# A change to a kernel

A Trainium2 kernel in raw Bass. Each change is traced through the code before it is run; then its result is given, and at the end why.

## The inputs

From the reference program:

~~~python
kernel_name = 'mk_seq_preln_d1_jaxref_r8_09df77'
_drawn_inputs = setup_inputs
def setup_inputs(seed: int=0):
    np.random.seed(seed)
    _w = jnp.asarray
    def _L0_attn_setup():
        import jax, jax.numpy as jnp
        import numpy as np
        HIDDEN = 512
        HEADS = 32
        D_K = HIDDEN // HEADS
        key = jax.random.key(seed)
        ks = jax.random.split(key, 5)
        scale = 1.0 / np.sqrt(HIDDEN)
        x = jax.random.normal(ks[0], (2, 256, HIDDEN), dtype=jnp.float32)
        w_q = jax.random.uniform(ks[1], (HIDDEN, HIDDEN), jnp.float32, -scale, scale)
        w_k = jax.random.uniform(ks[2], (HIDDEN, HIDDEN), jnp.float32, -scale, scale)
        w_v = jax.random.uniform(ks[3], (HIDDEN, HIDDEN), jnp.float32, -scale, scale)
        w_o = jax.random.uniform(ks[4], (HIDDEN, HIDDEN), jnp.float32, -scale, scale)
        return {'x': x, 'w_q': w_q, 'w_k': w_k, 'w_v': w_v, 'w_o': w_o}
    _L0_attn_in = _L0_attn_setup()
    def _L0_ffn_setup():
        import jax, jax.numpy as jnp
        import numpy as np
        import math
        SQRT7 = math.sqrt(7.0)
        EPS = 1e-05
        def int4_quant(x):
            beta = jnp.mean(jnp.abs(x), axis=-1, keepdims=True)
            x_q = jnp.clip(jnp.round(x * SQRT7 / (beta + EPS)), -8, 7)
            return x_q * (beta * SQRT7) / SQRT7
        def int8_quant(x):
            gamma = jnp.max(jnp.abs(x), axis=-1, keepdims=True)
            x_q = jnp.clip(jnp.round(x * 127.0 / (gamma + EPS)), -128, 127)
            return x_q * gamma / 127.0
        def bitlinear(x, w, scale):
            w_mean = jnp.mean(jnp.abs(w))
            w_q = jnp.clip(jnp.round(w / (w_mean + EPS)), -1.0, 1.0)
            w_eff = w_q * w_mean * scale
            return jnp.einsum('...i,oi->...o', x, w_eff)
        key = jax.random.key(seed)
        ks = jax.random.split(key, 4)
        H, I = (512, 1376)
        B, S = (2, 256)
        x = jax.random.normal(ks[0], (B, S, H), dtype=jnp.float32)
        w_gate = jax.random.uniform(ks[1], (I, H), jnp.float32, -1.0, 1.0) / np.sqrt(H)
        w_up = jax.random.uniform(ks[2], (I, H), jnp.float32, -1.0, 1.0) / np.sqrt(H)
        w_down = jax.random.uniform(ks[3], (H, I), jnp.float32, -1.0, 1.0) / np.sqrt(I)
        ones = jnp.ones((1,), jnp.float32)
        return {'x': x, 'w_gate': w_gate, 'w_up': w_up, 'w_down': w_down, 's_gate': ones, 's_up': ones, 's_down': ones}
    _L0_ffn_in = _L0_ffn_setup()
    _d = {'L0_attn_x': _L0_attn_in['x'], 'L0_attn_w_q': _L0_attn_in['w_q'], 'L0_attn_w_k': _L0_attn_in['w_k'], 'L0_attn_w_v': _L0_attn_in['w_v'], 'L0_attn_w_o': _L0_attn_in['w_o'], 'L0_ffn_w_gate': _L0_ffn_in['w_gate'], 'L0_ffn_w_up': _L0_ffn_in['w_up'], 'L0_ffn_w_down': _L0_ffn_in['w_down'], 'L0_ffn_s_gate': _L0_ffn_in['s_gate'], 'L0_ffn_s_up': _L0_ffn_in['s_up'], 'L0_ffn_s_down': _L0_ffn_in['s_down']}
    _x0 = _d['L0_attn_x']
    _d['L0_attn_x'] = jax.random.normal(jax.random.fold_in(jax.random.key(seed), 1), (2, 1024, 512), dtype=_x0.dtype)
    del _x0
    return _d
def setup_inputs(seed=0):
    import zlib
    import numpy as np
    out = dict(_drawn_inputs(seed))
    spreads = {}
    factors = {}
    for name, (base, spread) in spreads.items():
        noise = np.random.default_rng([zlib.crc32(name.encode()), seed]).standard_normal(out[name].shape)
        drawn = base * np.exp(spread * noise) if base else spread * noise
        out[name] = jnp.asarray(drawn.astype(out[name].dtype))
    for name, factor in factors.items():
        out[name] = (out[name] * factor).astype(out[name].dtype)
    return out
~~~

## The kernel

This version passes the check below. Parts that the changes do not touch are left out, as marked.

~~~python
from contextlib import ExitStack
import numpy as np
import concourse.bass as bass
from concourse import mybir
ALU = mybir.AluOpType
ACT = mybir.ActivationFunctionType
AX = mybir.AxisListType
F32 = mybir.dt.float32
BF16 = mybir.dt.bfloat16
FP16 = mybir.dt.float16
I32 = mybir.dt.int32
I16 = mybir.dt.int16
P = 128
BATCH, SEQ, HID = 2, 1024, 512
HEADS, DK = 32, 16
INTER = 1376
# ... lines 17 to 24 left out
BT = SEQ // P
KT = HID // P
SH = P // DK
SUPERS = BATCH * HEADS // SH
SPB = HEADS // SH
GH = 4
HALF = 512
KEYT = SEQ // P
STEPS = 4 * KEYT
EARLY_TRANSPOSES = {4: 8, 5: 10, 6: 12, 7: 14}
AHEAD = 16
SIDE = 64
PAIRS = SH // 2
ROWS = 3 * DK
AUG = ROWS + 2
AUX_HIGH, AUX_LOW = 32768.0, 8.0
HALF_RANGE = 32768.0
# ... lines 42 to 49 stand in the diff
WEIGHT_SUMS = (14, 19, 24)
WEIGHT_MEANS = (16, 21, 26)
WEIGHT_ROUNDS = (17, 22, 27)
JOBS = 4 * SUPERS
UNITS = 4 * SUPERS
UNIT_ITEMS = 32
SUP_ITEMS = 4 * UNIT_ITEMS
JOBS_AHEAD = 6
S_BANKS, T_BANK, T_BANKS, AV_BANK, JOB_BANK = 3, 3, 3, 6, 7
# ... lines 59 to 62 left out
CHUNKS = ((0, 512), (512, 512), (1024, INTER - 1024))
NCH = len(CHUNKS)
WCOL = KT * INTER
DCOL = IT * HID
XRING = 8
TAIL = 16
def build(nc, x, wqT, wkT, wvT, woT, wgT, wuT, wdT, s_gate, s_up, s_down, out):
    ctx = ExitStack()
    with ctx:
        def sb(name, shape, dt):
            return ctx.enter_context(nc.sbuf_tensor(name, shape, dt))
        def sem(name):
            return ctx.enter_context(nc.semaphore(name))
        parts_d = nc.dram_tensor("parts_d", [SUPERS, 2, SH, 2, DK, SEQ], FP16, kind="Internal").ap()
        att_d = nc.dram_tensor("att_d", [BATCH, 2 * DK, SH, SPB, SEQ], F32, kind="Internal").ap()
        rden_d = nc.dram_tensor("rden_d", [BATCH, SH, SPB, SEQ], F32, kind="Internal").ap()
        XV = sb("XV", [P, 4, 4096], F32)
        QK = sb("QK", [P, 2, PAIRS, 2, SEQ], FP16)
        PB = sb("PB", [P, 3, GH, HALF], F32)
        spl = sb("spl", [P, 2, 3, HALF], FP16)
        qk32 = sb("qk32", [P, 2, HALF], F32)
        Vg = sb("Vg", [P, 2, KEYT, GH, 32], F32)
        wqk = sb("wqk", [P, 2, 2, KT, HID], FP16)
        wo = sb("wo", [P, KT, HID], F32)
        OS = sb("OS", [P, 2, HALF], F32)
        tg = sb("tg", [P, KT, INTER], BF16)
        tu = sb("tu", [P, KT, INTER], BF16)
        td = sb("td", [P, IT, HID], BF16)
# ... lines 91 to 93 left out
        ones = sb("ones", [P, P], F32)
# ... lines 95 to 103 left out
        nmT = sb("nmT", [2 * GH, 2, HALF], FP16)
# ... lines 105 to 112 left out
        wtot = sb("wtot", [P, 3], F32)
        wmean = sb("wmean", [P, 3], F32)
# ... lines 115 to 130 left out
        def xin(t):
            if t < 4:
                return PB[:, 0, t]
            if t < BT:
                return XV[:, 3, (t - 4) * HID:(t - 3) * HID]
            return XV[:, 2, (t - BT) * HID:(t - BT + 1) * HID]
        xnr = PB[:, 1]
        tern = [tg[:, :, :].rearrange("p k n -> p (k n)"), tu[:, :, :].rearrange("p k n -> p (k n)"),
                td[:, :, :].rearrange("p k n -> p (k n)")]
        QUARTERS = (INTER, INTER, DCOL // 4)
        DQ = DCOL // 4
# ... lines 142 to 147 left out
        num = [XV[:, 1, :].rearrange("p (g t) -> p g t", g=SPB), XV[:, 2, :].rearrange("p (g t) -> p g t", g=SPB)]
        rdn = QK[:, :, :, :, :].rearrange("p s q h t -> p (s q h t)").bitcast(F32).rearrange(
            "p (b g t) -> p b g t", b=BATCH, g=SPB)
        den = qk32[:, :, 0:256]
        xh = XV[:, 0, 0:1024].rearrange("p (s n) -> p s n", s=2)
        att = XV[:, 0, 1024:2048].rearrange("p (s g t) -> p s g t", s=2, g=SPB)
        junk = XV[:, 0, 2048:2560]
        hin = XV[:, 3, 0:2 * INTER].rearrange("p (s n) -> p s n", s=2)
        rel = XV[:, 3, 2 * INTER:2 * INTER + 1024].rearrange("p (s n) -> p s n", s=2)
        xr = wqk[:, :, :, :, :].rearrange("p a b k n -> p (a b k n)").bitcast(F32).rearrange("p (t n) -> p t n", t=XRING)
        outt = PB[:, 1, 0:2]
# ... lines 159 to 161 left out
        xqT = vgb[:, 1024:2048].rearrange("p (s k t) -> p s k t", s=2, k=KT)
        qiT = PB[:, 2].rearrange("p h n -> p (h n)").bitcast(BF16)[:, 0:2 * IT * P].rearrange(
            "p (s k t) -> p s k t", s=2, k=IT)
        wraw = [t[:, :, :].rearrange("p k n -> p (k n)").bitcast(F32)[:, 0:KT * HID].rearrange("p (k n) -> p k n", k=KT)
                for t in (td, tu)] + [wo[:, :, :]]
        wv = PB[:, 2].rearrange("p h n -> p (h n)").bitcast(FP16).rearrange("p (a k n) -> p a k n", a=2, k=KT)
        wpart = [wqk[:, 0], wqk[:, 1], wv]
        xparts = [XV[:, b, :].bitcast(FP16).rearrange("p (a k t) -> p a k t", a=2, k=KT) for b in range(BATCH)]
        crow = OS[0:1, :, :].bitcast(FP16).rearrange("p r n -> p (r n)").rearrange("p (r n) -> p r n", r=2)
        ps = ctx.enter_context(nc.psum_tensor("ps", [P, 8, 512], F32))
        x_in = [sem(f"x_in{r}") for r in range(TILES)]
        s_in, wo_in = sem("s_in"), sem("wo_in")
        raw_in = [[sem(f"raw_in{w}_{h}") for h in range(2)] for w in range(3)]
        consts, ident_ok, id_zero = sem("consts"), sem("ident_ok"), sem("id_zero")
        bn_step, stats, var_ok, rs_ready = sem("bn_step"), sem("stats"), sem("var_ok"), sem("rs_ready")
        xn_ready, xt_psum, xt_copy = sem("xn_ready"), sem("xt_psum"), sem("xt_copy")
        v_psum, v_copy = sem("v_psum"), sem("v_copy")
        w_abs, w_tot, w_psum, w_fac, w_step = sem("w_abs"), sem("w_tot"), sem("w_psum"), sem("w_fac"), sem("w_step")
# ... lines 180 to 185 stand in the diff
        wn_in, wn_sum, wn_psum, wn_tot = [sem(f"wn_in{w}") for w in range(3)], sem("wn_sum"), sem("wn_psum"), sem("wn_tot")
        wn_pow, wn_step, wn_scale, es_ready = sem("wn_pow"), sem("wn_step"), sem("wn_scale"), sem("es_ready")
        w_high, w_low, xl_ready, v_back = sem("w_high"), sem("w_low"), sem("xl_ready"), sem("v_back")
        vg_ready, vg_ones = sem("vg_ready"), sem("vg_ones")
        s_psum, s_used = sem("s_psum"), sem("s_used")
        nm_ready, nm_step, nm_parts = sem("nm_ready"), sem("nm_step"), sem("nm_parts")
        rows_psum, rows_used = sem("rows_psum"), sem("rows_used")
        nm_in = [sem(f"nm_in{r}") for r in range(2)]
        st_psum, probs, av_done = sem("st_psum"), sem("probs"), sem("av_done")
        os_copy, os_out = sem("os_copy"), [sem(f"os_out{r}") for r in range(2)]
        den_in = [sem(f"den_in{b}") for b in range(2)]
        num_in = [sem(f"num_in{b}") for b in range(2)]
        rdn_in = [sem(f"rdn_in{b}") for b in range(2)]
        den_rec, rden_out = sem("den_rec"), sem("rden_out")
        xr_in = [sem(f"xr_in{r}") for r in range(XRING)]
        att_ready, o_psum, x2_ready, f_stats = sem("att_ready"), sem("o_psum"), sem("x2_ready"), sem("f_stats")
        f_bn, f_var, f_rs, xh_ready, x_abs = sem("f_bn"), sem("f_var"), sem("f_rs"), sem("xh_ready"), sem("x_abs")
        q_step, xq_ready, xq_psum, xq_copy = sem("q_step"), sem("xq_ready"), sem("xq_psum"), sem("xq_copy")
        g_psum, u_psum, rel_ready, sq_ready = sem("g_psum"), sem("u_psum"), sem("rel_ready"), sem("sq_ready")
        h_ready, hm_step, hs_ready, y_ready = sem("h_ready"), sem("hm_step"), sem("hs_ready"), sem("y_ready")
        hmx_ready, hw_ready, agu_ready, gu_step, magic_set = (sem("hmx_ready"), sem("hw_ready"), sem("agu_ready"),
                                                              sem("gu_step"), sem("magic_set"))
        qt_psum, qt_copy, d_psum, o_ready = sem("qt_psum"), sem("qt_copy"), sem("d_psum"), sem("o_ready")
        out_done = [sem(f"out_done{r}") for r in range(4)]
        scal_ok, down_zero, waits_carried = sem("scal_ok"), sem("down_zero"), sem("waits_carried")
# ... lines 211 to 214 left out
        def first(n, limit):
            return isinstance(n, int) and n < limit
        def step_items(step):
            found = []
            for j in range(4):
                n = (step + AHEAD) * 4 + j
                found.append((n // SUP_ITEMS, n % SUP_ITEMS // UNIT_ITEMS, n % UNIT_ITEMS))
            return found
# ... lines 223 to 229 stand in the diff
            return tile_place(at - 1, ROWS_AT, 3) + 1
        def rows_bank(at):
            return JOB_BANK if at == 0 else tile_bank_of(rows_place(at))
        def tile_bank_of(place):
            return T_BANK + place % T_BANKS
        def job_of(n):
            return n // 4, 1 - n % 4 // 2, n % 2
        def job_bank(n):
            return AV_BANK + (n + 1) % 2 if n < JOBS_AHEAD else JOB_BANK
        def job_in(unit):
            n = unit + JOBS_AHEAD
            return n if 0 <= unit and n < JOBS else None
        def tile_bank(t):
            return t % 4 if t < BT else 6 + t % 2
        def pe_tile_transpose(pe, t):
            pe.wait_ge(xn_ready, t + 1)
            back = 4 if t < BT else 2
            if t == BT:
                pe.wait_ge(job_copy, JOBS_AHEAD)
            elif t >= back:
                pe.wait_ge(xt_copy, t - back + 1)
                pe.wait_ge(xl_ready, t - back + 1)
            for k in range(KT):
                last = nc.tensor.transpose(ps[:, tile_bank(t), k * P:(k + 1) * P], xnr[:, t % 4, k * P:(k + 1) * P], ident[:])
            last.then_inc(xt_psum, 1)
        PRODUCTS = ((0, 0), (0, 1), (1, 0))
        def pe_tile_values(pe, t, k):
            if k == 0:
                if t == 0:
                    pe.wait_ge(w_low, 3)
                    pe.wait_ge(scal_ok, 1)
                if t in (0, 4, 8, 12):
                    pe.wait_ge(xt_copy, t + 4)
                    pe.wait_ge(xl_ready, t + 4)
                if t >= 2:
                    pe.wait_ge(v_copy, t - 1)
            for m, (a, b) in enumerate(PRODUCTS):
                last = nc.tensor.matmul(ps[:, 4 + t % 2, :], xparts[t // BT][:, a, k, t % BT * P:(t % BT + 1) * P],
# ... lines 268 to 293 stand in the diff
                    pe.wait_ge(xl_ready, 4 + 4 * half)
                    if n >= 2:
                        pe.wait_ge(job_copy, n - 1)
            group = sup % SPB
            last = nc.tensor.matmul(ps[:, job_bank(n), :], wqk[:, qk, a, k, group * P:(group + 1) * P],
# ... lines 299 to 304 stand in the diff
            set_, half = unit // 2, unit % 2
            at = item_at(sup, unit, k)
            if k == 0:
                if unit == 0:
                    pe.wait_ge(k_stack, sup * 64 + 64)
                if unit < 2:
                    pe.wait_ge(q_stack[half], sup * 64 + 64)
# ... lines 312 to 316 left out
            rows = slice(side * SIDE, side * SIDE + ROWS)
            nc.tensor.matmul(ps[:, at % S_BANKS, :],
                             QK[rows, sup % 2, 2 * set_ + p, 0, half * HALF + qt * P:half * HALF + (qt + 1) * P],
                             QK[rows, sup % 2, 2 * set_ + p, 1, kh * HALF:(kh + 1) * HALF],
                             start=True, stop=True).then_inc(s_psum, 1)
        def pe_tile_free(pe, place):
            taken = place - T_BANKS
            if taken < 0:
                return
            at, k = taken // UNIT_TILES, taken % UNIT_TILES
# ... lines 327 to 332 stand in the diff
            pe.wait_ge(nm_parts, unit + 1)
            if unit == 0:
                pe.wait_ge(xt_copy, TILES)
                pe.wait_ge(xl_ready, TILES)
            else:
                pe_tile_free(pe, rows_place(unit))
            dst = ps[0:2 * GH, rows_bank(unit), :].bitcast(FP16)
            for qt in range(4):
                last = nc.tensor.transpose(dst[:, qt * P:(qt + 1) * P],
                                           nmb[:, qt, :, :, :].rearrange("p s a h -> p (s a h)"), identh[:])
            last.then_inc(rows_psum, 1)
# ... lines 344 to 350 stand in the diff
                if sup == 0 and unit == 0:
                    pe.wait_ge(aux_in, 128)
                    pe.wait_ge(v_copy, TILES)
            pe_tile_free(pe, place)
            rows = slice(side * SIDE, side * SIDE + AUG)
            nc.tensor.matmul(ps[:, tile_bank_of(place), :],
                             QK[rows, sup % 2, 2 * set_ + p, 1, kt * P:(kt + 1) * P],
                             QK[rows, sup % 2, 2 * set_ + p, 0, half * HALF:(half + 1) * HALF],
                             start=True, stop=True).then_inc(st_psum, 1)
        def pe_av(pe, sup, step):
            unit, kt = step // KEYT, step % KEYT
            set_, at = unit // 2, sup * 4 + unit
            pe.wait_ge(probs, sup * 4 * STEPS + (4 * step + 4))
            if kt == 0:
# ... lines 365 to 368 left out
            for h in range(GH):
                last = nc.tensor.matmul(ps[32 * h:32 * h + 32, AV_BANK, :], Vg[:, set_, kt, h, :],
                                        PB[:, (sup * STEPS + step) % 3, h, :], start=(kt == 0), stop=(kt == KEYT - 1))
            last.then_inc(av_done, 1)
        def pe_superunit(pe, sup, last):
            for step in range(STEPS):
                at, r = sup * 4 + step // KEYT, step % KEYT
                def score(j):
                    ahead, unit, k = step_items(step)[j]
                    if not (last and ahead):
                        pe_scores(pe, sup + ahead, unit, k)
                def tile(i):
                    pe_scoresT(pe, sup, step, i)
# ... lines 382 to 485 stand in the diff
                for step in range(STEPS - LATE, STEPS):
                    pe_av(pe, sup, step)
        def out_bank(t):
            return t % 2 if t < BT else 0
        def pe_attention_out(pe, t, groups=range(SPB)):
            for g in groups:
                if g == 0:
# ... lines 493 to 496 left out
                    elif t < BT:
# ... lines 498 to 500 left out
                last = nc.tensor.matmul(ps[:, out_bank(t), :], att[:, t % 2, g, :], wo[:, g, :],
                                        start=(g == 0), stop=(g == SPB - 1))
                if g == SPB - 1:
                    last.then_inc(o_psum, 1)
        def pe_xq_transpose(pe, t):
# ... lines 506 to 508 left out
            dst = ps[:, 1, :].bitcast(BF16)
            for k in range(KT):
                last = nc.tensor.transpose(dst[:, k * P:(k + 1) * P], xh16[:, t % 2, k * P:(k + 1) * P], identb[:])
            last.then_inc(xq_psum, 1)
        def pe_gate_up(pe, t, c):
# ... lines 514 to 516 left out
            for w, bank, done, used in ((tg, 2, g_psum, rel_ready), (tu, 4, u_psum, h_ready)):
                if n >= 2:
                    pe.wait_ge(used, n - 1)
                for k in range(KT):
                    last = nc.tensor.matmul(ps[:, bank + n % 2, 0:width], xqT[:, t % 2, k, :],
                                            w[:, k, at:at + width], start=(k == 0), stop=(k == KT - 1))
                last.then_inc(done, 1)
        def pe_inner_transpose(pe, t):
# ... lines 525 to 527 left out
            for k in (8, 9, 10, 0, 1, 2, 3, 4, 5, 6, 7):
                n = P if k < IT - 1 else ILAST
                dst = ps[:, 6, :].bitcast(BF16)[0:n, k * P:(k + 1) * P] if k < 8 else \
                    ps[:, 1, :].bitcast(BF16)[0:n, (k - 4) * P:(k - 3) * P]
                last = nc.tensor.transpose(dst, hin16[:, t % 2, k * P:k * P + n], identb[:])
                if k in (10, 7):
                    last.then_inc(qt_psum, 1)
        def pe_down(pe, t):
# ... lines 536 to 538 left out
            for k in range(IT):
                n = P if k < IT - 1 else ILAST
                last = nc.tensor.matmul(ps[:, 7, :], qiT[0:n, t % 2, k, :], td[0:n, k, :],
                                        start=(k == 0), stop=(k == IT - 1))
            last.then_inc(d_psum, 1)
# ... lines 544 to 546 left out
        def _(pe):
# ... lines 548 to 557 left out
            for n in range(JOBS_AHEAD):
                for m in range(3 * KT):
                    pe_job(pe, n, m)
# ... lines 561 to 564 left out
                if n == 3:
                    pe.wait_ge(s_in, 48)
                    nc.tensor.matmul(ps[:, 4, 0:3], ones[0:1, :], srow[:], start=True, stop=True).then_inc(s_psum3, 1)
# ... lines 568 to 573 left out
            for t in range(TILES):
# ... lines 575 to 577 left out
                for k in range(KT):
# ... lines 579 to 587 left out
            pe.wait_ge(rows_used, UNITS)
# ... lines 589 to 607 left out
        def act_tile_copy(act, t):
            b = t // BT
            act.wait_ge(xt_psum, t + 1)
            nc.scalar.activation(xparts[b][:, 0, :, t % BT * P:(t % BT + 1) * P],
                                 ps[:, tile_bank(t), :].rearrange("p (k t) -> p k t", k=KT), ACT.Copy, scale=X_SCALE)\
                .then_inc(xt_copy, 1)
        def act_value_copy(act, t):
# ... lines 615 to 617 left out
            nc.scalar.activation(XV[:, 3 - t // BT, t % BT * HID:(t % BT + 1) * HID], ps[:, 4 + t % 2, :], ACT.Copy,
                                 scale=vback[:, 1:2])\
                .then_inc(v_copy, 1)
        def act_job(act, n):
            act.wait_ge(job_psum, n + 1)
            if n >= 2:
                act.wait_ge(job_split, n - 1)
            nc.scalar.activation(qk32[:, n % 2, :], ps[:, job_bank(n), :], ACT.Copy,
                                 scale=1.0 / (X_SCALE * W_SCALE)).then_inc(job_copy, 1)
# ... lines 627 to 630 left out
        def act_weights(act, w, c, n):
            act.wait_ge(wn_scale, CHAIN.index(w) + 1)
            act.wait_ge(wn_sum, CHAIN.index(w) + 1)
            nc.scalar.activation(wpart[w][:, 0, :, c:c + n], wraw[w][:, :, c:c + n], ACT.Copy, scale=wscale[:, w:w + 1])\
                .then_inc(w_high, 1)
        def act_abs(act, w, q):
            act.wait_ge(raw_in[w][q // 2], 48 if (w, q // 2) == (2, 1) else 32)
            if w > 0 and q == 0:
                act.wait_ge(w_low, 5)
# ... lines 640 to 644 left out
                act.wait_ge(magic_set, 2)
            act.wait_ge(w_round[w], q + 1)
            nc.scalar.activation(ternq(w, q), raw(w, q), ACT.Sign, bias=magic_neg[:]).then_inc(w_tern[w], 1)
        exp_reg = nc.scalar.alloc_register("exp_reg")
        def act_exp(act, sup, step, i):
            n = sup * 4 * STEPS + 4 * step + i
            at = sup * STEPS + step
# ... lines 652 to 658 stand in the diff
            act.wait_ge(os_out[at % 2], 16 * (at // 2 + 1))
            nc.scalar.activation(OS[:, at % 2, :], ps[:, AV_BANK, :], ACT.Copy).then_inc(os_copy, 1)
        def act_rows(act, at):
            act.wait_ge(rows_psum, at + 1)
            act.wait_ge(nm_in[at % 2], 32 * (at // 2 + 1))
            nc.scalar.activation(nmT[:, at % 2, :], ps[0:2 * GH, rows_bank(at), :].bitcast(FP16)[:, 0:HALF],
                                 ACT.Copy).then_inc(rows_used, 1)
        def act_superunit(act, sup, last):
            for step in range(STEPS):
# ... lines 668 to 678 stand in the diff
                if r in (4, 6):
                    for w in range(3):
                        if at - WEIGHT_SUMS[w] in (0, 1):
                            act_abs(act, w, 2 * (at - WEIGHT_SUMS[w]) + r // 6)
                        if at - WEIGHT_ROUNDS[w] in (0, 1):
                            act_ternary(act, w, 2 * (at - WEIGHT_ROUNDS[w]) + r // 6)
                if last and step in (22, 24):
                    act_abs_x(act, (step - 22) // 2)
            if last:
                act_sums(act, UNITS - 1)
        def act_abs_x(act, t):
# ... lines 690 to 694 left out
            nc.scalar.activation(junk, xh[:, t % 2, :], ACT.Abs, scale=1.0 / HID,
                                 accum_out=bsum[:, t % 4:t % 4 + 1]).then_inc(x_abs, 1)
        def act_xq_copy(act, t):
# ... lines 698 to 700 left out
            nc.scalar.activation(xqT[:, t % 2].rearrange("p k t -> p (k t)"), ps[:, 1, :].bitcast(I16)[:, 0:HID],
                                 ACT.Copy, bias=-INT_BIAS).then_inc(xq_copy, 1)
        def act_gate(act, t, c):
# ... lines 704 to 707 left out
            nc.scalar.activation(rel[:, n % 2, 0:width], ps[:, 2 + n % 2, 0:width], ACT.Relu,
# ... lines 709 to 715 left out
        def act_inner_copy(act, t):
# ... lines 717 to 719 left out
            src = ps[:, 1, :].bitcast(I16)
# ... lines 721 to 725 left out
            nc.scalar.activation(qiT[:, t % 2, 0:8, :].rearrange("p k t -> p (k t)"), ps[:, 6, :].bitcast(I16),
                                 ACT.Copy, bias=-INT_BIAS).then_inc(qt_copy, 1)
        @block.scalar
        def _(act):
# ... lines 730 to 744 left out
            act_weights(act, 2, 0, HID)
# ... lines 746 to 782 left out
        def dve_stats(dve, j):
# ... lines 784 to 786 left out
            for r in range(4):
                last = nc.vector.bn_aggr(bag[:, r, :], bst[:, r, :])
            last.then_inc(stats, 1)
        def dve_normalise(dve, t):
# ... lines 791 to 795 left out
            nc.vector.tensor_scalar(xnr[:, t % 4, :], xin(t), bag[:, t % 4, 0:1], rstd[:, t % 4:t % 4 + 1],
                                    ALU.subtract, ALU.mult).then_inc(xn_ready, 1)
        def dve_tiles(dve, j):
            for r in range(4):
                dve_bn(dve, j * 4 + r)
            dve_stats(dve, j)
            for r in range(4):
                dve_normalise(dve, j * 4 + r)
        def dve_total(dve, w):
            dve.wait_ge(w_abs, 4 * w + 4)
# ... lines 806 to 812 stand in the diff
            nc.vector.tensor_tensor(wfac[:, w:w + 1], scal[:, w:w + 1], wmean[:, w:w + 1], ALU.mult)\
                .then_inc(w_step, 1)
            dve.wait_ge(w_step, 3 * w + 3)
            nc.vector.reciprocal(wrec[:, w:w + 1], wrec[:, w:w + 1]).then_inc(w_fac, 1)
        def dve_total_squares(dve, w):
            c = CHAIN.index(w)
            dve.wait_ge(wn_psum, c + 1)
            nc.vector.tensor_scalar(sqtot[:, w:w + 1], ps[:, NORM_BANK[w], w:w + 1], 1e-30, None, ALU.max).then_inc(wn_tot, 1)
        def dve_scales(dve, w):
            c = CHAIN.index(w)
            own = qkscale[:, w:w + 1]
            dve.wait_ge(wn_pow, c + 1)
            nc.vector.tensor_scalar(own, rnorm[:, w:w + 1], HALF_RANGE / float(np.sqrt(HID)), None, ALU.mult)\
# ... lines 826 to 829 left out
            nc.vector.tensor_scalar(wscale[:, w:w + 1], own, W_SCALE, None, ALU.mult).then_inc(wn_scale, 1)
        def dve_exp_scale(dve):
            nc.vector.tensor_tensor(expscale[:, 0:1], qkscale[:, 0:1], qkscale[:, 1:2], ALU.mult).then_inc(wn_step, 1)
# ... lines 833 to 835 left out
            nc.vector.tensor_scalar(expscale[:, 2:3], expscale[:, 1:2], 1.0 / float(np.sqrt(DK)), None, ALU.mult)\
                .then_inc(es_ready, 1)
        def dve_v_back(dve):
            dve.wait_ge(wn_scale, 3)
            nc.vector.tensor_scalar(vback[:, 0:1], wscale[:, 2:3], X_SCALE, None, ALU.mult).then_inc(wn_step, 1)
            dve.wait_ge(wn_step, 9)
            nc.vector.reciprocal(vback[:, 1:2], vback[:, 0:1]).then_inc(v_back, 1)
        def dve_weights(dve, w, c, n, order):
            dve.wait_ge(w_high, order)
            nc.vector.scalar_tensor_tensor(out=wpart[w][:, 1, :, c:c + n], in0=wraw[w][:, :, c:c + n], scalar=wscale[:, w:w + 1],
                                           in1=wpart[w][:, 0, :, c:c + n], op0=ALU.mult, op1=ALU.subtract).then_inc(w_low, 1)
        def dve_tile_rest(dve, t):
            dve.wait_ge(xt_copy, t + 1)
            high = xparts[t // BT][:, 0, :, t % BT * P:(t % BT + 1) * P]
            nc.vector.scalar_tensor_tensor(out=xparts[t // BT][:, 1, :, t % BT * P:(t % BT + 1) * P],
                                           in0=ps[:, tile_bank(t), :].rearrange("p (k t) -> p k t", k=KT), scalar=X_SCALE,
                                           in1=high, op0=ALU.mult, op1=ALU.subtract).then_inc(xl_ready, 1)
        def dve_max(dve, sup, unit, k):
            qt, p, side, kh = item_of(k)
            idx = qt * 4 + side * 2 + p
# ... lines 856 to 860 left out
            nc.vector.tensor_reduce(mx[:, v % 2, idx, kh:kh + 1], ps[:, at % S_BANKS, :], AX.X, ALU.max).then_inc(s_used, 1)
            if k == UNIT_ITEMS - 1:
                dve.wait_ge(s_used, at + 1)
                if v >= 2:
                    dve.wait_ge(nm_parts, v - 1)
                nc.vector.tensor_reduce(nm[:, v % 2, :], mx[:, v % 2, :, :], AX.X, ALU.max, negate=True).then_inc(nm_ready, 1)
        def dve_superunit(dve, sup, last):
            for step in range(STEPS):
                at, r = sup * 4 + step // KEYT, step % KEYT
# ... lines 870 to 876 stand in the diff
                        dve_max(dve, sup + a, u, k)
                if last and step == 0:
                    dve_reciprocal(dve, 0)
            if last:
                dve_tail(dve)
        def dve_tail(dve):
            nc.vector.tensor_scalar(wfd[:], wfac[:, 2:3], 1.0 / 127.0, None, ALU.mult).then_inc(scal_ok, 1)
            dve.wait_ge(scal_ok, 2)
            nc.vector.tensor_copy(gu[:, 0:2], wfac[:, 0:2]).then_inc(gu_step, 1)
            nc.vector.tensor_scalar(gu[:, 2:3], wfac[:, 1:2], -1.0, None, ALU.mult).then_inc(gu_step, 1)
# ... lines 887 to 901 left out
        def dve_x2(dve, t):
# ... lines 903 to 905 left out
            nc.vector.tensor_tensor(xs, ps[:, out_bank(t), :], xs, ALU.add).then_inc(x2_ready, 1)
# ... lines 907 to 915 left out
        def dve_quant(dve, t):
# ... lines 917 to 920 left out
            nc.vector.tensor_scalar(bq[:, s, 0:1], mean, frstd[:, t:t + 1], Q_EPS, ALU.mult, ALU.add).then_inc(q_step, 1)
# ... lines 922 to 924 left out
            nc.vector.tensor_scalar(agu[:, s, :], gu[:], mean, frstd[:, t:t + 1], ALU.mult, ALU.mult).then_inc(agu_ready, 1)
# ... lines 926 to 928 left out
            nc.vector.tensor_scalar(bq[:, s, 2:3], bq[:, s, 1:2], frstd[:, t:t + 1], SQRT7, ALU.mult, ALU.mult)\
                .then_inc(q_step, 1)
            dve.wait_ge(q_step, n + 3)
            nc.vector.tensor_scalar(xh[:, s, :], xh[:, s, :], bq[:, s, 2:3], MAGIC16, ALU.mult, ALU.add).then_inc(q_step, 1)
# ... lines 933 to 935 left out
        def dve_inner(dve, t, c):
# ... lines 937 to 942 left out
            nc.vector.tensor_tensor(chunk, ps[:, 4 + n % 2, 0:width], rel[:, n % 2, 0:width], ALU.mult).then_inc(h_ready, 1)
# ... lines 944 to 946 left out
        def dve_inner_scale(dve, t):
# ... lines 948 to 955 left out
            nc.vector.tensor_scalar(h[:, 0:1], top, agu[:, s, 2:3], Q_EPS, ALU.mult, ALU.add).then_inc(hm_step, 1)
            nc.vector.tensor_scalar(h[:, 3:4], top, agu[:, s, 2:3], wfd[:, 0:1], ALU.mult, ALU.mult).then_inc(hw_ready, 1)
# ... lines 958 to 960 left out
            nc.vector.tensor_scalar(h[:, 2:3], h[:, 1:2], agu[:, s, 1:2], 127.0, ALU.mult, ALU.mult).then_inc(hs_ready, 1)
        def dve_out(dve, t):
# ... lines 963 to 966 left out
            nc.vector.scalar_tensor_tensor(out=outt[:, t % 2, :], in0=ps[:, 7, :], scalar=hm[:, t % 2, 3:4],
                                           in1=xr[:, t % XRING, :], op0=ALU.mult, op1=ALU.add).then_inc(o_ready, 1)
# ... lines 969 to 971 left out
        def _(dve):
# ... lines 973 to 1007 left out
            dve_weights(dve, 2, 0, HID, 3)
            dve.wait_ge(s_psum3, 1)
            nc.vector.tensor_copy(scal[:], ps[:, 4, 0:3]).then_inc(scal_ok, 1)
# ... lines 1011 to 1047 left out
        def cast(out_, in_):
            return nc.gpsimd.tensor_scalar(out_, in_, 1.0, 0.0, ALU.mult, ALU.add)
        def pool_split_job(pool, n):
            s = n % 2
            own_wait(pool, job_copy, n + 1)
# ... lines 1053 to 1057 left out
        def pool_split_max(pool, sup, unit):
# ... lines 1059 to 1067 left out
            nc.gpsimd.tensor_scalar(high, v, 1.0 / AUX_HIGH, 0.0, ALU.mult, ALU.add).then_inc(nm_step, 1)
            own_wait(pool, nm_step, n + 1)
            nc.gpsimd.tensor_scalar(w, high, AUX_HIGH, 0.0, ALU.mult, ALU.add).then_inc(nm_step, 1)
# ... lines 1071 to 1073 left out
            nc.gpsimd.tensor_scalar(low, w, 1.0 / AUX_LOW, 0.0, ALU.mult, ALU.add).then_inc(nm_parts, 1)
        def pool_values(pool, sup, set_, batch, group):
            if isinstance(batch, int):
                src = XV[:, 3 - batch, :].rearrange("p (k n) -> p k n", k=KEYT)
            else:
                flat = XV[:, 2:4, :].rearrange("p a n -> p (a n)")
                src = flat[:, bass.ds((1 - batch) * 4096, 4096)].rearrange("p (k n) -> p k n", k=KEYT)
            src = src[:, :, bass.ds(group * P + set_ * 64, 64)].rearrange("p k (h d) -> p k h d", h=GH)
            nc.gpsimd.tensor_copy(Vg[:, set_, :, :, 0:DK], src).then_inc(vg_ready, 1)
        def pool_round(pool, w, q):
# ... lines 1084 to 1086 left out
            nc.gpsimd.tensor_scalar(raw(w, q), raw(w, q), wrec[:, w:w + 1], MAGIC, ALU.mult, ALU.add).then_inc(w_round[w], 1)
        def pool_superunit(pool, sup, batch, group, nbatch, ngroup, last):
            for step in range(0, STEPS, KEYT):
                at = sup * 4 + step // KEYT
                if at + 1 < UNITS:
                    pool_split_max(pool, (at + 1) // 4, (at + 1) % 4)
                if job_in(at - 1):
                    pool_split_job(pool, job_in(at - 1))
                if step == 0:
                    own_wait(pool, av_done, sup * STEPS)
                    pool_values(pool, sup, 1, batch, group)
                if step == 2 * KEYT and not last:
# ... lines 1099 to 1107 left out
                if at == WEIGHT_ROUNDS[1] + 2:
                    own_wait(pool, w_tern[1], 4)
                    own_wait(pool, vg_ready, 2 * (at // 4) + 2)
                    nc.gpsimd.memset(XV[ILAST:P, 3, 2 * DQ - HID:2 * DQ], 0.0).then_inc(down_zero, 1)
                    pool.wait_ge(down_zero, 1)
        def pool_att(pool, t):
# ... lines 1114 to 1124 left out
            nc.gpsimd.tensor_tensor(att[:, t % 2, :, :], num[b][:, :, at:at + P], rdn[:, b, :, at:at + P], ALU.mult)\
                .then_inc(att_ready, 1)
        def pool_rstd(pool, t):
            r = t % 4
            own_wait(pool, f_stats, t + 1)
            nc.gpsimd.tensor_scalar(vpe[:, r:r + 1], fbag[:, t, 1:2], LN_EPS, 1.0, ALU.add, ALU.mult).then_inc(f_var, 1)
# ... lines 1131 to 1133 left out
        def _(pool):
# ... lines 1135 to 1140 left out
            g.memset(ones[:], 1.0).then_inc(consts, 1)
# ... lines 1142 to 1145 left out
            def rstds(j):
                own_wait(pool, stats, j + 1)
                if not first(j, 1):
                    own_wait(pool, xn_ready, j * 4)
                g.tensor_scalar(vpe[:], bag[:, :, 1], LN_EPS, 1.0, ALU.add, ALU.mult).then_inc(var_ok, 1)
# ... lines 1151 to 1163 left out
            def norm_root(w):
                own_wait(pool, wn_tot, CHAIN.index(w) + 1)
# ... lines 1166 to 1182 left out
            for sup in range(SUPERS):
                pool_superunit(pool, sup, sup // SPB, sup % SPB, (sup + 1) // SPB, (sup + 1) % SPB, sup == SUPERS - 1)
# ... lines 1185 to 1188 left out
        def sp_parts_out(sp, n):
            sup, qk, half = job_of(n)
            sp.wait_ge(job_split, n + 1)
            for part in range(2):
                dst = parts_d[sup, qk, :, part, :, half * HALF:(half + 1) * HALF]
                sp.dma_start(dst, spl[:, n % 2, part, :]).then_inc(parts_out[n % 2], 16)
        def sp_stack(sp, sup, qk, start, n, landed):
            heads = parts_d[sup, qk].rearrange("(p s) a d t -> s (a d) p t", s=2)
            for side in range(2):
                at = side * SIDE
                high, both = heads[side, 0:DK, :, start:start + n], heads[side, :, :, start:start + n]
                for first_row, src in ((0, high), (DK, both)) if qk == 0 else ((0, both), (2 * DK, high)):
                    rows = src.shape[0]
                    sp.dma_start(QK[at + first_row:at + first_row + rows, sup % 2, :, qk, start:start + n], src)\
# ... lines 1203 to 1209 left out
        def sp_stack_q(sp, sup, half):
            sp.wait_ge(parts_out[half], sup * 64 + 64)
            sp_stack(sp, sup, 0, half * HALF, HALF, q_stack[half])
# ... lines 1213 to 1219 left out
        def sp_max_rows(sp, at):
            sup, unit = at // 4, at % 4
            set_, half = unit // 2, unit % 2
            sp.wait_ge(rows_used, at + 1)
            for side in range(2):
                row = side * SIDE + ROWS
                sp.dma_start(QK[row:row + 2, sup % 2, 2 * set_:2 * set_ + 2, 0, half * HALF:(half + 1) * HALF],
                             nmT[side * GH:(side + 1) * GH, at % 2, :]).then_inc(nm_in[half], 16)
        def sp_sums_out(sp, at):
            unit, batch, group = at % 4, at // 4 // SPB, at // 4 % SPB
            gl, half = unit // 2, unit % 2
# ... lines 1231 to 1274 left out
        def sp_tail_loads(sp):
            sp.wait_ge(job_split, 4 * SUPERS)
            for r in range(2):
                sp.wait_ge(os_out[r], 32 * SPB + 16)
# ... lines 1279 to 1285 left out
        def sp_weight_half(sp, w, h):
            if w == 0:
                if h == 0:
                    sp.wait_ge(job_psum, 4 * SPB)
                else:
                    sp.wait_ge(vg_ready, 2 * SPB)
# ... lines 1292 to 1298 left out
            half = 2 * DQ
# ... lines 1300 to 1303 left out
            if off:
                sp.dma_start(dst[:, 0:HID - off], w[:, k0, off:HID]).then_inc(landed, 16)
# ... lines 1306 to 1310 left out
            if src_k < IT - 1:
                sp.dma_start(dst[:, c:half], w[:, src_k, 0:half - c]).then_inc(landed, 16)
            else:
                sp.dma_start(dst[0:ILAST, c:half], wdT[(IT - 1) * P:, :]).then_inc(landed, 16)
        @block.sync
        def _(sp):
# ... lines 1317 to 1320 left out
            def tiles(j):
# ... lines 1322 to 1381 left out
~~~

## The check

Each version is built for the chip and then run in the instruction-level simulator with its race detector on. The run must end, and the outputs must be finite and agree with the reference within bounds. A version can fail by a data race, a semaphore race, a deadlock, NaN or inf, wrong values, a read of memory that it has not written, or a refusal by the build. The simulator fills memory that was never written with NaN and refuses most reads of bytes that still belong to an earlier tile.

## Change 1, to the kernel above

~~~diff
--- before.py
+++ after.py
@@ -42,8 +42,14 @@
 EXPONENT = 0x7F800000
 IT = (INTER + P - 1) // P
 ILAST = INTER - (IT - 1) * P
-MEAN_BANK = 7
+MEAN_COLUMN = 256
 LATE = 1
+ORDER = ("STtsTAhthshs", "htthsThsAsTshR", "hshthsTsTASth", "hsThtSTsASt",
+         "TtShShhhTShStA", "StShThhtSsTA", "tTTssSAthS", "tSThTShStAs")
+SCORE_SIDES = tuple("Ss".index(c) for c in "".join(ORDER) if c in "Ss")
+TILE_SIDES = tuple(tuple("Tt".index(c) for c in step if c in "Tt") for step in ORDER)
+PIECES_BEFORE = tuple("".join(ORDER[:r]).count("h") for r in range(9))
+HALF_PIECES = 24
 ROWS_AT = 1
 UNIT_TILES = 4 * KEYT + 1
 WEIGHT_LOADS = (13, 18, 23)
@@ -180,6 +186,7 @@
         w_round, w_tern = ([sem(f"{name}{w}") for w in range(3)] for name in ("w_round", "w_tern"))
         s_psum3 = sem("s_psum3")
         job_psum, job_copy, job_split, spl_step = sem("job_psum"), sem("job_copy"), sem("job_split"), sem("spl_step")
+        job_top = sem("job_top")
         parts_out = [sem(f"parts_out{r}") for r in range(2)]
         k_stack, q_stack = sem("k_stack"), [sem(f"q_stack{h}") for h in range(2)]
         aux_set, aux_in = sem("aux_set"), sem("aux_in")
@@ -223,7 +230,12 @@
         def item_at(sup, unit, k):
             return sup * SUP_ITEMS + unit * UNIT_ITEMS + k
         def item_of(k):
-            return k // 8, k // 4 % 2, 1 - k % 2, k // 2 % 2
+            side = SCORE_SIDES[k]
+            c = SCORE_SIDES[:k].count(side)
+            return c // 4, c // 2 % 2, side, c % 2
+        def tile_head(r, i):
+            side = TILE_SIDES[r][i]
+            return 2 * TILE_SIDES[r][:i].count(side) + side
         def tile_place(at, r, i):
             return UNIT_TILES * at + 4 * r + i + (1 if r > ROWS_AT else 0)
         def rows_place(at):
@@ -268,26 +280,28 @@
                                         wv[:, b, k, :], start=(k == 0 and m == 0), stop=(k == KT - 1 and m == 2))
             if k == KT - 1:
                 last.then_inc(v_psum, 1)
+        def mean_at(w):
+            return ps[:, rows_bank(WEIGHT_MEANS[w] + 1), MEAN_COLUMN + w:MEAN_COLUMN + w + 1]
         def pe_mean(pe, w):
             pe.wait_ge(w_tot, w + 1)
-            pe.wait_ge(job_copy, WEIGHT_MEANS[w] + JOBS_AHEAD)
-            nc.tensor.matmul(ps[:, MEAN_BANK, 8 * w:8 * w + 1], ones[:], wtot[:, w:w + 1], start=True, stop=True)\
+            pe_tile_free(pe, rows_place(WEIGHT_MEANS[w] + 1))
+            nc.tensor.matmul(mean_at(w), ones[:], wtot[:, w:w + 1], start=True, stop=True)\
                 .then_inc(w_psum, 1)
         def pe_norm(pe, w):
             pe.wait_ge(wn_sum, CHAIN.index(w) + 1)
             nc.tensor.matmul(ps[:, NORM_BANK[w], w:w + 1], ones[:], sqsum[:, w:w + 1], start=True, stop=True)\
                 .then_inc(wn_psum, 1)
+        def pe_job_free(pe, n):
+            pe.wait_ge(job_copy, n)
+            pe.wait_ge(w_low, 5)
+            if n == JOBS_AHEAD:
+                pe.wait_ge(rows_used, 1)
         def pe_job(pe, n, m):
             sup, qk, half = job_of(n)
             k, (a, b) = m // 3, PRODUCTS[m % 3]
             if m == 0:
                 if n >= JOBS_AHEAD:
-                    pe.wait_ge(job_copy, n)
-                    pe.wait_ge(w_low, 5)
-                    if n == JOBS_AHEAD:
-                        pe.wait_ge(rows_used, 1)
-                    if n - JOBS_AHEAD in WEIGHT_MEANS:
-                        pe.wait_ge(w_step, 3 * WEIGHT_MEANS.index(n - JOBS_AHEAD) + 1)
+                    pe_job_free(pe, n)
                 else:
                     pe.wait_ge(w_low, 2 - qk)
                     pe.wait_ge(xt_copy, 4 + 4 * half)
@@ -299,6 +313,22 @@
                                     xparts[sup // SPB][:, b, k, half * HALF:(half + 1) * HALF],
                                     start=(m == 0), stop=(m == 3 * KT - 1))
             if m == 3 * KT - 1:
+                last.then_inc(job_psum, 1)
+        def pe_half_job(pe, n, m):
+            sup, qk, half = job_of(n)
+            side, c = m // (3 * KT), m % (3 * KT)
+            k, (a, b) = c // 3, PRODUCTS[c % 3]
+            if m == 0:
+                pe_job_free(pe, n)
+            if m == 3 * KT:
+                pe.wait_ge(job_top, n - JOBS_AHEAD + 1)
+            group, rows = sup % SPB, slice(side * SIDE, side * SIDE + SIDE)
+            last = nc.tensor.matmul(ps[:, job_bank(n), :], wqk[rows, qk, a, k, group * P:(group + 1) * P],
+                                    xparts[sup // SPB][rows, b, k, half * HALF:(half + 1) * HALF],
+                                    start=(m == 0), stop=(m == HALF_PIECES - 1))
+            if m == 3 * KT - 1:
+                last.then_inc(job_top, 1)
+            if m == HALF_PIECES - 1:
                 last.then_inc(job_psum, 1)
         def pe_scores(pe, sup, unit, k):
             qt, p, side, kh = item_of(k)
@@ -327,6 +357,8 @@
             rows = 4 * ROWS_AT + 4
             if k == rows and at + 1 < UNITS:
                 pe.wait_ge(rows_used, at + 2)
+                if at in WEIGHT_MEANS:
+                    pe.wait_ge(w_step, 3 * WEIGHT_MEANS.index(at) + 1)
             else:
                 pe.wait_ge(probs, 4 * KEYT * at + k - (1 if k > rows else 0) + 1)
         def pe_max_rows(pe, unit):
@@ -344,7 +376,7 @@
         def pe_scoresT(pe, sup, step, i):
             unit, kt = step // KEYT, step % KEYT
             set_, half = unit // 2, unit % 2
-            side, p = i % 2, i // 2
+            p, side = tile_head(kt, i) // 2, tile_head(kt, i) % 2
             place = tile_place(sup * 4 + unit, kt, i)
             if kt == 0 and i == 0:
                 pe.wait_ge(nm_in[half], sup * 64 + 32 * (set_ + 2))
@@ -382,104 +414,31 @@
                 def values():
                     if at * KEYT + r >= LATE:
                         pe_av(pe, (at * KEYT + r - LATE) // STEPS, (at * KEYT + r - LATE) % STEPS)
-                def pieces(first, end):
+                def piece(m):
                     if job_in(at):
-                        for m in range(first, end):
-                            pe_job(pe, job_in(at), m)
+                        pe_half_job(pe, job_in(at), m)
                 def rows():
                     if at + 1 < UNITS:
                         pe_max_rows(pe, at + 1)
                 def means():
                     if at in WEIGHT_MEANS:
                         pe_mean(pe, WEIGHT_MEANS.index(at))
-                if r == 0:
-                    tile(0)
-                    tile(1)
-                    score(0)
-                    tile(2)
-                    score(1)
-                    score(2)
-                    values()
-                    score(3)
-                    tile(3)
-                    means()
-                elif r == 1:
-                    score(0)
-                    tile(0)
-                    pieces(0, 1)
-                    tile(1)
-                    score(1)
-                    values()
-                    score(2)
-                    tile(2)
-                    tile(3)
-                    score(3)
-                    rows()
-                elif r == 2:
-                    pieces(1, 3)
-                    score(0)
-                    tile(0)
-                    tile(1)
-                    score(1)
-                    pieces(3, 4)
-                    score(2)
-                    tile(2)
-                    tile(3)
-                    score(3)
-                    values()
-                elif r == 3:
-                    score(0)
-                    tile(0)
-                    tile(1)
-                    score(1)
-                    score(2)
-                    tile(2)
-                    values()
-                    score(3)
-                    tile(3)
-                elif r == 4:
-                    tile(0)
-                    score(0)
-                    pieces(4, 7)
-                    score(1)
-                    tile(1)
-                    score(2)
-                    tile(2)
-                    score(3)
-                    tile(3)
-                    values()
-                elif r == 5:
-                    tile(0)
-                    score(0)
-                    score(1)
-                    tile(1)
-                    tile(2)
-                    score(2)
-                    values()
-                    tile(3)
-                    score(3)
-                elif r == 6:
-                    score(0)
-                    tile(0)
-                    pieces(7, 9)
-                    tile(1)
-                    score(1)
-                    score(2)
-                    tile(2)
-                    values()
-                    tile(3)
-                    score(3)
-                elif r == 7:
-                    score(0)
-                    tile(0)
-                    tile(1)
-                    score(1)
-                    pieces(9, 12)
-                    tile(2)
-                    score(2)
-                    score(3)
-                    tile(3)
-                    values()
+                scores, tiles, halves = 0, 0, PIECES_BEFORE[r]
+                for what in ORDER[r]:
+                    if what in "Ss":
+                        score(scores)
+                        scores += 1
+                    elif what in "Tt":
+                        tile(tiles)
+                        tiles += 1
+                    elif what == "h":
+                        piece(halves)
+                        halves += 1
+                    elif what == "A":
+                        values()
+                    else:
+                        means()
+                        rows()
                 if last and step >= TAIL:
                     pe_attention_out(pe, (step - TAIL) // 2, range(step % 2 * 2, step % 2 * 2 + 2))
             if last:
@@ -652,7 +611,7 @@
             act.wait_ge(st_psum, n + 1)
             if i == 0 and at >= 3:
                 act.wait_ge(av_done, at - 2)
-            nc.scalar.activation(PB[:, at % 3, i, :], ps[:, tile_bank_of(tile_place(sup * 4 + step // KEYT, step % KEYT, i)), :],
+            nc.scalar.activation(PB[:, at % 3, tile_head(step % KEYT, i), :], ps[:, tile_bank_of(tile_place(sup * 4 + step // KEYT, step % KEYT, i)), :],
                                  ACT.Exp, scale=exp_reg).then_inc(probs, 1)
         def act_sums(act, at):
             act.wait_ge(av_done, KEYT * (at + 1))
@@ -668,11 +627,11 @@
                 at, r = sup * 4 + step // KEYT, step % KEYT
                 if r == 0 and job_in(at - 1):
                     act_job(act, job_in(at - 1))
+                if r == 1 and at > 0:
+                    act_sums(act, at - 1)
                 act_exp(act, sup, step, 0)
                 act_exp(act, sup, step, 1)
                 act_exp(act, sup, step, 2)
-                if r == 0 and at > 0:
-                    act_sums(act, at - 1)
                 act_exp(act, sup, step, 3)
                 if r == 1 and at + 1 < UNITS:
                     act_rows(act, at + 1)
@@ -806,7 +765,7 @@
             nc.vector.reduce_sum(wtot[:, w:w + 1], wsum[:, w, :], AX.X).then_inc(w_tot, 1)
         def dve_factor(dve, w):
             dve.wait_ge(w_psum, w + 1)
-            nc.vector.tensor_scalar(wmean[:, w:w + 1], ps[:, MEAN_BANK, 8 * w:8 * w + 1], 1.0 / (INTER * HID), None, ALU.mult)\
+            nc.vector.tensor_scalar(wmean[:, w:w + 1], mean_at(w), 1.0 / (INTER * HID), None, ALU.mult)\
                 .then_inc(w_step, 1)
             dve.wait_ge(w_step, 3 * w + 1)
             nc.vector.tensor_scalar(wrec[:, w:w + 1], wmean[:, w:w + 1], Q_EPS, None, ALU.add).then_inc(w_step, 1)
@@ -870,7 +829,7 @@
                 if at in WEIGHT_MEANS:
                     if r == 0:
                         dve_total(dve, WEIGHT_MEANS.index(at))
-                    if r == 1:
+                    if r == 2:
                         dve_factor(dve, WEIGHT_MEANS.index(at))
                 for a, u, k in step_items(step):
                     if not (last and a):
~~~

### Trace

1. The diff, hunk by hunk.
 - Constants: `MEAN_BANK` gives way to `MEAN_COLUMN = 256`. `ORDER`, `SCORE_SIDES`, `TILE_SIDES`, `PIECES_BEFORE` and `HALF_PIECES = 24` are new.
 - Semaphore `job_top` is new.
 - `item_of` takes its side from `SCORE_SIDES`; `tile_head` is new.
 - `mean_at(w)` moves the mean from bank 7 to `rows_bank(WEIGHT_MEANS[w] + 1)`, column 256+w. `pe_job_free` and `pe_half_job` (two 64-row halves) are new.
 - `pe_tile_free` gains a `w_step` wait.
 - `pe_scoresT` takes its side and pair from `tile_head`.
 - `pe_superunit` is driven by `ORDER`; `means()` moves from r=0 to R at r=1.
 - `act_exp` writes PB slot `tile_head`; `act_sums` moves from r=0 to the start of r=1.
 - `dve_factor` reads `mean_at(w)` and moves from r=1 to r=2.

2. Counts in `ORDER`. Scores per string are 4 in all eight. Their sides are r0 0111, r1 1111, r2 1110, r3 1010, r4 0000, r5 0001, r6 1100, r7 0001, which gives 16 of each side. With `c // 4, c // 2 % 2, side, c % 2` and c in 0..15, every (qt, p, side, kh) occurs once. `step_items` gives k = 4r+j because AHEAD=16 is two whole units, so index and side agree with the string. Pieces are 3, 4, 4, 2, 5, 3, 1, 2, in total 24 = `HALF_PIECES`. Each string has one A, and R stands only in r1.

3. Tiles. The sides are r0 0101, r1 1100, r2 1001, r3 0101, r4 0101, r5 1010, r6 1001, r7 1001, two of each everywhere. `tile_head` is therefore a permutation of 0..3. The former head i had p=i//2 and side=i%2, and the new head decomposes the same way. ACT writes PB[.., head] and `pe_av` reads heads 0..3 after `probs` reaches 4*step+4, so all four slots are written. The PB slot is still guarded at i==0 by `av_done`.

4. Half jobs. Are side 0 and side 1 accumulated in one bank from different row tiles without an order? The Trainium skill's PSUM page says that two TensorE writes from different row tiles into one bank collide. Piece 11 increments `job_top`, and piece 12 waits `job_top >= n - 6 + 1`, which is 1 for n=6 and 26 for n=31. The increment is attached to the matmul, so the first half is complete. The next job's piece 0 waits `job_copy >= n`, after the copy. The flags are start at m=0 and stop at m=23, with 12 products per half over 64 rows; the sum is the same as 12 products over 128 rows. Closed.

5. Other row-tile neighbours. Scores go to banks 0..2, tiles to 3..5, AV to 6 and jobs to 7. A tile bank is reused only after `probs`. The score wait for reuse is in the left-out lines 312 to 316, which the change does not alter. Score and tile matmuls on opposite sides can overlap, but in different banks.

6. The first piece now falls in r0. For n=6 it waits `rows_used >= 1`. Tile 0 of r0 already waits `nm_in[0] >= 64`, and `sp_max_rows` adds to that only after `rows_used >= at + 1`. No new cycle arises there. `w_low >= 5` has most of its increments in left-out DVE prologue lines; the printed superunit body adds none.

7. `act_sums(at-1)` at r=1. It waits `av_done >= 8*at`, whose last value matmul is A of PE step r0. That A needs only the probabilities of the previous step. PE's A at r1 may wait for the sums copy in left-out lines, but of this unit's tiles ACT needs only r0's before that copy, and all r0 tiles are issued. PE tiles 0..2 of r1 have relative places 4, 5, 6 and wait exps 1, 2, 3 of r0. Tile 3 waits the first exp of r1, which follows the copy, and A precedes it. No cycle.

8. R at r1. The relative rows place is 8, so `taken` is 5 and the wait is for exp k=5, meaning r1 i=1. It comes after tile 3 on PE and before `act_rows`. In r2, tiles 0 and 1 (places 9, 10) wait exps 6 and 7. Tile 2 (place 11) has taken=8 and waits `rows_used` and `w_step >= 3*w+1`. `dve_factor` runs before the r2 maxima and waits only `w_psum`, issued at R. No deadlock.

9. The mean's bytes. For at=16, rows_place(17) = 33*16+8 = 536 and the bank is 3+536%3 = 5. The row transposes write `dst[:, qt * P:(qt + 1) * P]` as fp16 columns 0..511, which are fp32 columns 0..255 on partitions 0..7. The mean is in columns 256..258, so no byte is shared. The former tile in bank 5 was read, because `pe_mean` calls `pe_tile_free`. The next tile in bank 5 waits for the factor's read. Byte ordering is closed. Each group is one matmul or a transpose, so cleared written bits cost no sum.

10. Is the bank itself kept to one engine at a time? PE issues the mean matmul (`w_psum`), then `rows()` at once. Its waits are `nm_parts >= 18` and the same `pe_tile_free` already passed. Four transposes then write bank 5, quadrant 0. DVE's `dve_factor` waits `w_psum >= 1` and reads `mean_at(0)` on all 128 partitions, quadrant 0 included. No wait orders that read before the transposes, because `w_step` is checked only by tile 2 of r2. None orders it after them either: DVE before it needs only the r1 scores, all issued ahead of R, and nothing of `rows_psum`.

11. Does `nm_parts` hold the transposes back? The scores of unit at+1 are computed in unit at-1, so Pool's split of at+1 can be finished by r1 of unit at. The transposes may follow the mean directly, the moment at which `w_psum` also releases DVE. If DVE is still in a 512-column maximum, the read comes later and may meet `act_rows`, which waits `rows_psum` and reads the same bank and quadrant, again unordered with DVE. The PSUM page counts disjoint columns and read against read as collisions.

12. The former code had no such overlap. The mean stood in bank 7 after `job_copy`, and the next job waited `w_step` before its first write. That wait has moved behind the transposes, so the protection left with it. The pattern recurs for at=21 and at=26.

13. Remaining places. The tail of the last superunit issues no scores with `ahead`. `job_in` is None from at=26, and the mean at 26 no longer needs `job_copy`. `mean_at` is a [P,1] fp32 PSUM read by DVE and a 1-column matmul output, both legal.

14. Weighing. Permutations, counts, half-job order and waits all close. The one open place is the bank shared by the mean read and the row transposes or rows copy. The bytes are disjoint, so it fails only if the check treats a bank as one resource. By the hardware rule it is a conflict that nothing orders, first at unit 16. The forecast is a PSUM bank conflict, with considerable doubt because a detector that works by bytes would let it pass.

Verdict before the run: it fails with a data race (chance of passing: 48 in 100).

### Result

The version failed with a data race.

~~~text
PsumBankConflict: PSUM bank conflict (core 0): DVE READ(ps) and the earlier PE WRITE(ps) both use PSUM bank 5, partitions 0-31, and nothing orders them: the earlier instruction is PE instruction #2416 and engine DVE is only synchronized with PE instructions through #2412.
Prior Instruction I-3943 :  PE Matmult out=[dt.float16@ps_set+5504:[[8192, 8], [1, 128]]] in=[dt.float16@identh_set:[[128, 128], [1, 128]], dt.float16@nmb_set+24:[[32, 128], [1, 8]]] start_tensor_calc=True stop_tensor_calc=True is_transpose=True tile_size=(128, 32) tile_position=(0, 0)  update:S[rows_psum]++1
Current Instruction I-12596 : DVE TensorScalarPtr wait:S[w_psum]>=1 out=[dt.float32@wmean_set:[[3, 128], [1, 1]]] in=[dt.float32@ps_set+2816:[[4096, 128], [1, 1]], 0.000001419422238372093] op0=AluOpType.mult reverse0=False op1=AluOpType.bypass reverse1=False apply_transpose=False is_tensor_scalar_addr=False is_scalar_tensor_tensor=False is_tensor_tensor_scan=False negate_second_output=False  update:S[w_step]++1
~~~

## Trying a fix

Step 10 found it: `mean_at(0)`, ps+2816, is bank 5, column 256; the prior write, fp16 offset 5504, is the fourth row transpose. DVE's `w_psum` wait covers PE only through #2412, not #2416. The `w_step` wait belongs before the transposes in `pe_max_rows`.

~~~diff
--- before.py
+++ after.py
@@ -358,10 +358,10 @@
             if k == rows and at + 1 < UNITS:
                 pe.wait_ge(rows_used, at + 2)
-                if at in WEIGHT_MEANS:
-                    pe.wait_ge(w_step, 3 * WEIGHT_MEANS.index(at) + 1)
             else:
                 pe.wait_ge(probs, 4 * KEYT * at + k - (1 if k > rows else 0) + 1)
         def pe_max_rows(pe, unit):
             pe.wait_ge(nm_parts, unit + 1)
+            if unit - 1 in WEIGHT_MEANS:
+                pe.wait_ge(w_step, 3 * WEIGHT_MEANS.index(unit - 1) + 1)
             if unit == 0:
                 pe.wait_ge(xt_copy, TILES)
~~~

The transposes of units 17, 22 and 27 now follow the first `w_step` increment of their weight, hence DVE's read; `act_rows` and the next tile follow through `rows_psum` and `rows_used`. The new risk is a deadlock, but before `dve_factor` DVE needs only r1's four scores and the mean, all issued ahead. Left-out waits and a fault hidden behind unit 16, in the half jobs or the reordered units, remain possible. Chance of passing: 87 in 100.

The patched version passed the check.

The pass bears out that `w_step` ahead of the transposes orders DVE's read before them, and that PE's wait there ends in no deadlock; the patched version was not run on a chip. The patch cures the fault. It gives up the overlap of the row transposes with DVE's mean read at three units. The same wait between `means()` and `rows()` would also do.

## Why change 1 failed

The deciding rule, from the Trainium skill's PSUM page, is that two engines may not use the same bank and 32-partition quadrant at once, disjoint columns included. Before the change the mean had bank 7 after `job_copy`, and the next job waited for `w_step` before writing there. An actual overlap raises `PSUM_COLLISION` and can return wrong data; whether the accesses of the failing version overlap on a chip was not tested.

The trace in hindsight. Step 10 decided it: "No wait orders that read before the transposes". Steps 9 and 12 gave the right bank and the lost protection. The result settles step 14's doubt about a byte-wise detector: disjoint bytes are still refused.

Step 8 is false in a detail, "waits only `w_psum`": `dve_factor` also waits for `w_step` at 3*w+1 and 3*w+3. Both are met by DVE's own preceding increments, so the error does not touch the finding.

Step 11's second conflict, ACT's row copy against the DVE read, is not in the message. The patched version orders it too: `act_rows` waits for `rows_psum`, and the transposes that raise it now follow the read.

Step 5 is too broad in "A tile bank is reused only after `probs`": the slot that held the row transposes is reused after `rows_used`, as step 8 says, and in the failing version also after `w_step` at a mean unit. Steps 5, 6 and 7 lean partly on left-out lines and say so.

To carry over. When a small PSUM result moves into a bank that other operations use, check that its write and its read are each ordered against every access that a different engine makes to that bank and quadrant, even where the columns are disjoint.
